# A change to a kernel

A Trainium2 kernel in Tile for eight cores. Each change is traced through the code before it is run; then its result is given, and at the end why.

## The inputs

From the reference program:

~~~python
kernel_name = 'mk_conv_seq_d1_conv_nhwc256_r2_4ada1e'
~~~

The reference program's inputs, by name, type and shape, before any split over the cores:

~~~text
x: bfloat16 [16, 32, 32, 128]
L0_conv_ln_gamma: bfloat16 [128]
L0_conv_ln_beta: bfloat16 [128]
L0_conv_mlp_w1: bfloat16 [32, 4]
L0_conv_mlp_b1: bfloat16 [32]
L0_conv_mlp_w2: bfloat16 [4, 32]
L0_conv_mlp_b2: bfloat16 [4]
L0_conv_in_w: bfloat16 [256, 128]
L0_conv_in_b: bfloat16 [256]
L0_conv_gru_wih_f: bfloat16 [384, 256]
L0_conv_gru_whh_f: bfloat16 [384, 128]
L0_conv_gru_bih_f: bfloat16 [384]
L0_conv_gru_bhh_f: bfloat16 [384]
L0_conv_gru_wih_b: bfloat16 [384, 256]
L0_conv_gru_whh_b: bfloat16 [384, 128]
L0_conv_gru_bih_b: bfloat16 [384]
L0_conv_gru_bhh_b: bfloat16 [384]
L0_conv_out_w: bfloat16 [128, 256]
L0_conv_out_b: bfloat16 [128]
~~~

## The kernel

This version passes the check below.

~~~python
import numpy as np
import ml_dtypes
import concourse.bass as bass
import concourse.tile as tile
from concourse import mybir
from concourse.libnrt import PhysicalAddress, get_dma_mask_from_physical, logical_to_physical_core_id
from contextlib import ExitStack
F32, BF16, F16, I32, I16 = mybir.dt.float32, mybir.dt.bfloat16, mybir.dt.float16, mybir.dt.int32, mybir.dt.int16
AF = mybir.ActivationFunctionType
ALU = mybir.AluOpType
AX = mybir.AxisListType.X
L, K, NCH, G = 16, 20, 64, 2
NG = 70
NC = {"f": 64, "b": 65}
DEL = 14
PIECES = {7: (0, [6, 7]), 9: (1, [4, 5, 8, 9]), 11: (2, [2, 3, 10, 11]), 13: (3, [0, 1, 12, 13]), 15: (4, [14, 15])}
PHI = {
    "f": dict(Rx=(-462, 20), Rq=(-399, 146), Ru=(-182, 177), HNx=(-778, -304), HNq=(-530, -31), HNu=(126, 282), Zx=(-192, -346), Zh=(258, 543), Nx=(828, 909), NI=(990, 1325), r=(-513, -609), z=(261, -404), n=(763, 589), t=(-1384, -1154), q=(-1146, -944), u=(-653, -217), h=(-269, 401)),
    "b": dict(Rx=(20, 286), Rq=(35, 304), Ru=(134, 514), HNx=(-303, 82), HNq=(209, 535), HNu=(338, 573), Zx=(601, -109), Zh=(663, 598), Nx=(1069, 1157), NI=(1136, 1489), r=(-374, -483), z=(470, 335), n=(836, 638), t=(-1347, -1140), q=(-996, -900), u=(-364, 112), h=(347, 427)),
    "o": dict(om0=(400, 1664), om1=(1186, 716), oe0=(800, 694), oe1=(1586, 551)),
}
NEEDS = {
    "Rq": [("Rx", 0), ("q", -1)], "Ru": [("Rq", 0), ("Rx", 0), ("u", -1)], "HNq": [("HNx", 0), ("q", -1)],
    "HNu": [("HNq", 0), ("HNx", 0), ("u", -1)], "Zh": [("Zx", 0), ("h", -1)], "NI": [("Nx", 0), ("t", 0)],
    "r": [("Ru", 0), ("Rx", 0)], "z": [("Zh", 0), ("Zx", 0)], "n": [("NI", 0)], "t": [("HNu", 0), ("HNx", 0), ("r", 0)],
    "q": [("z", 0), ("h", -1)], "u": [("z", 0), ("n", 0)], "h": [("u", 0), ("q", 0)],
    "Rx": [("n", -1)], "Nx": [("r", 0)], "Zx": [("z", -1)], "HNx": [("t", -1)],
}
def input_shard_spec():
    return {"x": (("core_a", "core_b", "hbm"), None, None, None)}
def _consts():
    p = np.arange(128)
    i, row, half = p % 2, p // 4, (p // 2) % 2
    srow = np.zeros((128, 32), np.float32)
    srow[p, row] = 1
    edge = np.zeros((128, 32), np.float32)
    for r in range(1, 31):
        edge[row == r + 1, r] = 1
        edge[row == r - 1, r] = -1
    mask = np.zeros((128, 2, 2, 16), np.float32)
    mask[p, i, half, :] = 1
    R = np.zeros((32, 34), np.float32)
    src = np.clip((np.arange(32, dtype=np.float32) + 0.5) * np.float32(34 / 32) - 0.5, 0, 33)
    i0 = np.floor(src).astype(int)
    i1 = np.minimum(i0 + 1, 33)
    w = src - i0
    R[np.arange(32), i0] += 1 - w
    R[np.arange(32), i1] += w
    P = np.zeros((34, 32), np.float32)
    P[np.arange(1, 33), np.arange(32)] = 1
    P[0, 1] = 1
    P[33, 30] = 1
    AT = np.zeros((128, 32), np.float32)
    AT[:32] = (R @ P).T
    wv = np.full(32, 3.0, np.float32)
    wv[[0, 31]] = 2
    W = np.zeros((128, 32), np.float32)
    W[:32] = np.outer(wv, wv) / 9.0 / 1024.0
    e127 = np.zeros((128, 128), np.float32)
    e127[0, 127] = 1
    pack = np.concatenate([srow, edge, mask.reshape(128, 64), AT, -AT, W], axis=1).astype(np.float32)
    idb = np.concatenate([np.eye(128), e127], axis=1).astype(ml_dtypes.bfloat16)
    return pack, idb
def kernel(tc, ins, outs):
    nc = tc.nc
    x, out = ins["x"], outs[0]
    P = lambda n: ins["L0_conv_" + n]
    pack, idb = _consts()
    packT = nc.inline_tensor(pack, name="c_pack")
    idbT = nc.inline_tensor(idb, name="c_idb")
    V, S, T, GP = nc.vector, nc.scalar, nc.tensor, nc.gpsimd
    PS = bass.MemoryType.PSUM
    fl = lambda ap: ap.rearrange("p a b -> p (a b)")
    with ExitStack() as es:
        per = es.enter_context(tc.tile_pool(name="per", bufs=1))
        wrk = es.enter_context(tc.tile_pool(name="wrk", bufs=3))
        S.preload_act_table(AF.Sqrt)
        xh = per.tile([128, 16, 128], BF16, name="xh")
        xq = x[:, :, :, :].flatten().rearrange("(i c t e) -> i c t e", i=2, c=64, t=16)
        idt = per.tile([128, 256], BF16, name="idt")
        h0_, h1_ = slice(0, 8), slice(8, 16)
        nc.sync.dma_start(out=xh[0:128:2, h0_], in_=xq[0][:, h0_])
        nc.scalar.dma_start(out=xh[1:128:2, h0_], in_=xq[1][:, h0_])
        nc.sync.dma_start(out=idt[:], in_=idbT[:, :])
        nc.scalar.dma_start(out=xh[1:128:2, h1_], in_=xq[1][:, h1_])
        nc.sync.dma_start(out=xh[0:128:2, h1_], in_=xq[0][:, h1_])
        wih, whh, brow = {}, {}, {}
        for d in "fb":
            wih[d] = per.tile([128, 3, 256], BF16, name="wih" + d)
            whh[d] = per.tile([128, 3, 128], BF16, name="whh" + d)
            brow[d] = per.tile([1, 768], BF16, name="brow" + d)
        inw = per.tile([128, 2, 128], BF16, name="inw")
        oww = per.tile([128, 256], BF16, name="oww")
        identb, e127 = idt[:, 0:128], idt[0:1, 128:256]
        cp = per.tile([128, 224], F32, name="cp")
        gcol = per.tile([128, 1], BF16, name="gcol")
        gb = per.tile([128, 2, 128], BF16, name="gb")
        inb = per.tile([128, 2], BF16, name="inb")
        w1 = per.tile([32, 32, 4], BF16, name="w1")
        b1 = per.tile([1, 32], BF16, name="b1")
        w2 = per.tile([32, 4], BF16, name="w2")
        b2 = per.tile([1, 4], BF16, name="b2")
        ob = per.tile([128, 128], BF16, name="ob")
        row = lambda n: P(n)[:].rearrange("(a k) -> a k", a=1)
        with nc.allow_non_contiguous_dma(reason="small parameter rows"):
            GP.dma_start(out=gcol[:], in_=P("ln_gamma")[:].rearrange("(p k) -> p k", k=1))
            nc.scalar.dma_start(out=wih["f"][:], in_=P("gru_wih_f")[:, :].rearrange("(k p) d -> p k d", p=128))
            nc.sync.dma_start(out=wih["b"][:], in_=P("gru_wih_b")[:, :].rearrange("(k p) d -> p k d", p=128))
            nc.sync.dma_start(out=inw[:], in_=P("in_w")[:, :].rearrange("(k p) c -> p k c", p=128))
            GP.dma_start(out=gb[:, 0, :], in_=P("ln_gamma")[:].partition_broadcast(128))
            GP.dma_start(out=gb[:, 1, :], in_=P("ln_beta")[:].partition_broadcast(128))
            GP.dma_start(out=cp[:], in_=packT[:, :])
            for d in "fb":
                nc.sync.dma_start(out=brow[d][:, 0:384], in_=row("gru_bih_" + d))
                nc.sync.dma_start(out=brow[d][:, 384:768], in_=row("gru_bhh_" + d))
            GP.dma_start(out=inb[:], in_=P("in_b")[:].rearrange("(k p) -> p k", p=128))
            GP.dma_start(out=w1[:].rearrange("p a b -> p (a b)"), in_=P("mlp_w1")[:, :].flatten().partition_broadcast(32))
            GP.dma_start(out=w2[:], in_=P("mlp_w2")[:, :].rearrange("a b -> b a"))
            GP.dma_start(out=b2[:], in_=row("mlp_b2"))
            GP.dma_start(out=b1[:], in_=row("mlp_b1"))
            nc.sync.dma_start(out=whh["f"][:], in_=P("gru_whh_f")[:, :].rearrange("(k p) d -> p k d", p=128))
            nc.sync.dma_start(out=whh["b"][:], in_=P("gru_whh_b")[:, :].rearrange("(k p) d -> p k d", p=128))
            nc.sync.dma_start(out=oww[:], in_=P("out_w")[:, :])
            GP.dma_start(out=ob[:], in_=P("out_b")[:].partition_broadcast(128))
        srow, edge, msk = cp[:, 0:32], cp[:, 32:64], cp[:, 64:128].rearrange("p (a b) -> p a b", a=4)
        AT, nAT, Wt = cp[0:32, 128:160], cp[0:32, 160:192], cp[0:32, 192:224]
        WxT, WhT, WhN, wT = {}, {}, {}, {}
        for d in "fb":
            wT[d] = per.tile([128, 2, 384], F16, name="wT" + d)
            WxT[d] = per.tile([128, 512], F16, name="WxT" + d)
            WhT[d] = per.tile([128, 384], F16, name="WhT" + d)
            WhN[d] = per.tile([128, 256], F16, name="WhN" + d)
        sb = lambda nm, shp, dt=F32: per.tile(shp, dt, name=nm)
        WoT = sb("WoT", [128, 2, 128], F16)
        ident16 = sb("ident16", [128, 128], F16)
        ones = sb("ones", [1, 128])
        o32 = sb("o32", [32, 128])
        dgx = sb("dgx", [128, 2, 32])
        xT = sb("xT", [128, 16, 64, G], F16)
        xD = sb("xD", [128, 16, 64, G], F16)
        xS = sb("xS", [128, 16, NG, G], F16)
        xnh = sb("xnh", [128, 16, 128], F16)
        xr = sb("xr", [128, 16, 128], BF16)
        V.memset(xnh[:, :, 127:128], 1.0)
        V.memset(ones[:], 1.0)
        onesb = sb("onesb", [1, 128], BF16)
        V.memset(onesb[:], 1.0)
        V.memset(o32[:], 1.0)
        V.memset(dgx[:], 0.0)
        V.memset(xS[:, :, 0:2, :], 0.0)
        V.memset(xS[:, :, 66:NG, :], 0.0)
        E = mybir.EngineType
        flag = sb("flag", [128, G], I16)
        def mkD(t, n=1, step=1, e=V):
            sl = bass.ds(t, n, step=step) if n > 1 else slice(t, t + 1)
            src_ = xT[:].rearrange("p a (r l h) i -> p l h a r i", r=2, l=16, h=2)[:, sl].bitcast(I32)
            e.tensor_tensor(
                xD[:, sl].rearrange("p l (h a r) i -> p l h a r i", h=2, a=16).bitcast(I32),
                src_, xT[:, sl].rearrange("p l (h a r) i -> p l h a r i", h=2, a=16).bitcast(I32), ALU.bitwise_xor)
        def select(t, n=1, step=1, e=V):
            sl = bass.ds(t, n, step=step) if n > 1 else slice(t, t + 1)
            e.scalar_tensor_tensor(
                xS[:, sl, 2:66, :].bitcast(I32), xD[:, sl].bitcast(I32), flag[:].bitcast(I32), xT[:, sl].bitcast(I32),
                ALU.bitwise_and, ALU.bitwise_xor)
        with tc.tile_pool(name="pp", bufs=3, space=PS) as pp, tc.tile_pool(name="pt", bufs=3, space=PS) as pt, tc.tile_pool(name="pg", bufs=2, space=PS) as pg, tc.manual_schedule(engines={E.PE, E.Activation, E.DVE}):
            X = sb("X", [128, 2, 128])
            X16 = sb("X16", [128, 2, 128], F16)
            xb2 = sb("xb2", [128, 2])
            junk = sb("junk", [128, 128])
            for k2 in range(2):
                GP.tensor_tensor(X[:, k2, :], inw[:, k2, :], gb[:, 0, :], ALU.mult)
                GP.tensor_scalar(X16[:, k2, 0:127], X[:, k2, 0:127], X[:, k2, 127:128], None, ALU.subtract)
            w1c = sb("w1c", [32, 3, 32])
            w2d = sb("w2d", [32, 1, 3])
            b2d = sb("b2d", [1, 1, 3])
            w1h = sb("w1h", [32, 32])
            def small():
                GP.tensor_scalar(w1h[:], w1[:, :, 2], 0.5, None, ALU.mult)
                for q in range(2):
                    GP.tensor_tensor(w1c[:, q, :], w1h[:], w1[:, :, q], ALU.add)
                GP.tensor_copy(w1c[:, 2, :], w1[:, :, 3])
                for src_, dst_, np_ in ((w2, w2d, 32), (b2, b2d, 1)):
                    GP.tensor_tensor(dst_[:, 0, 0:1], src_[:, 1:2], src_[:, 0:1], ALU.subtract)
                    GP.tensor_tensor(dst_[:, 0, 1:3], src_[:, 1:2].to_broadcast([np_, 2]), src_[:, 2:4], ALU.subtract)
            gs_ps = pg.tile([128, 16, 1], F32, name="gs_ps", tag="pg")
            def raw(b):
                ps = pt.tile([128, 4, 128], F32, name="psr", tag="pt")
                for j in range(4):
                    T.matmul(ps[:, j, :], xh[:, b * 4 + j, :], identb, start=True, stop=True)
                S.copy(xr[:, b * 4 : b * 4 + 4, :], ps[:])
            def gam(b):
                for t in range(b * 4, b * 4 + 4):
                    T.matmul(gs_ps[:, t, :], xr[:, t, :], gcol[:], start=True, stop=True)
            pst = {}
            def wtr(d, k2):
                ps = pp.tile([128, 512], F32, name="ps", tag="pp")
                for k3 in range(3):
                    T.matmul(ps[:, k3 * 128 : k3 * 128 + 128], wih[d][:, k3, k2 * 128 : k2 * 128 + 128], identb, start=True, stop=True)
                pst[d, k2] = ps
            def wev(d, k2):
                S.copy(wT[d][:, k2, :], pst[d, k2][:, 0:384])
            def htr(d):
                ps = pst[d, "h"]
                for k3 in range(3):
                    T.matmul(ps[:, k3 * 128 : k3 * 128 + 128], whh[d][:, k3, :], identb, start=True, stop=True)
                di = "fb".index(d)
                T.matmul(ps[:, 384:512], oww[:, di * 128 : di * 128 + 128], identb, start=True, stop=True)
                pst[d, "h"] = ps
            def hev(d):
                S.copy(WhT[d][:], pst[d, "h"][:, 0:384])
            def wxb(d):
                ps = pp.tile([128, 512], F32, name="ps", tag="pp")
                br = brow[d]
                T.matmul(ps[:, 0:384], e127, br[:, 0:384], start=True, stop=False)
                T.matmul(ps[:, 0:256], e127, br[:, 384:640], start=False, stop=False)
                T.matmul(ps[:, 384:512], e127, br[:, 640:768], start=False, stop=False)
                pst[d, "x"] = ps
            def wxm(d):
                ps = pst[d, "x"]
                T.matmul(ps[:, 0:384], X16[:, 0, :], wT[d][:, 0, :], start=False, stop=False)
                T.matmul(ps[:, 0:384], X16[:, 1, :], wT[d][:, 1, :], start=False, stop=True)
            def wxe(d):
                S.copy(WxT[d][:], pst[d, "x"][:])
            zero = sb("zero", [128, 512], BF16)
            V.memset(zero[:], 0.0)
            def warm(n, w):
                ps = pp.tile([128, 512], F32, name="ps", tag="pp")
                for _ in range(n):
                    T.matmul(ps[:, 0:w], zero[:, 0:128], zero[:, 0:w], start=True, stop=True)
            warm(7, 512)
            for b in range(4):
                raw(b)
            st = sb("st", [128, 16, 6])
            for t in range(16):
                V.bn_stats(st[:, t, :], xh[:, t, :])
            wtr("f", 0)
            wtr("f", 1)
            for b in range(4):
                gam(b)
            wtr("b", 0)
            wev("f", 0)
            wev("f", 1)
            wtr("b", 1)
            s2, df, vs, rstd, nmr = (sb(n, [128, 16]) for n in ("s2", "df", "vs", "rstd", "nmr"))
            V.tensor_tensor(df[:], st[:, :, 1], st[:, :, 4], ALU.subtract)
            V.tensor_tensor(vs[:], st[:, :, 2], st[:, :, 5], ALU.add)
            V.tensor_tensor(s2[:], st[:, :, 1], st[:, :, 4], ALU.add)
            V.scalar_tensor_tensor(df[:], df[:], 0.25, df[:], ALU.mult, ALU.mult)
            V.tensor_scalar(vs[:], vs[:], 1.0 / 128, 1e-5, ALU.mult, ALU.add)
            V.tensor_tensor(vs[:], vs[:], df[:], ALU.add)
            S.activation(rstd[:], vs[:], AF.Sqrt)
            S.preload_act_table(AF.Sigmoid)
            gsum = sb("gsum", [128, 1])
            V.tensor_reduce(gsum[:], gb[:, 0, :], AX, ALU.add)
            V.tensor_scalar(gsum[:], gsum[:], -0.5, None, ALU.mult)
            V.tensor_copy(ident16[:], identb)
            wxb("f")
            V.reciprocal(rstd[:], rstd[:])
            gray = sb("gray", [128, 16])
            V.scalar_tensor_tensor(gray[:], s2[:], gsum[:], gs_ps[:, :, 0], ALU.mult, ALU.add)
            V.scalar_tensor_tensor(nmr[:], s2[:], -0.5, rstd[:], ALU.mult, ALU.mult)
            V.scalar_tensor_tensor(gray[:], gray[:], 1.0 / 128, rstd[:], ALU.mult, ALU.mult)
            gx = sb("gx", [128, 4, 16])
            V.tensor_tensor(gx[:], msk, gray[:].rearrange("p (a b) -> p a b", a=1).to_broadcast([128, 4, 16]), ALU.mult)
            gxi = gx[:].rearrange("p (i h) t -> p i (h t)", i=2)
            V.tensor_tensor(dgx[:, :, 1:31], gxi[:, :, 2:32], gxi[:, :, 0:30], ALU.subtract)
            def norm(t, e):
                if e == "a":
                    S.activation(xnh[:, t, 0:127], xh[:, t, 0:127], AF.Identity, bias=nmr[:, t : t + 1], scale=rstd[:, t : t + 1])
                else:
                    (V if e == "v" else GP).tensor_scalar(xnh[:, t, 0:127], xh[:, t, 0:127], rstd[:, t : t + 1], nmr[:, t : t + 1], ALU.mult, ALU.add)
            psx = {}
            def tr(b):
                psx[b] = pt.tile([128, 4, 128], F32, name="psx", tag="pt")
                for j in range(4):
                    T.matmul(psx[b][:, j, :], xnh[:, b * 4 + j, :], ident16[:], start=True, stop=True)
            def ev(b, e, part=(0, 4)):
                o_ = xT[:, b * 4 + part[0] : b * 4 + part[1]].rearrange("p a c i -> p a (c i)")
                (S.copy if e == "a" else V.tensor_copy)(o_, psx[b][:, part[0] : part[1], :])
            D_ps = pg.tile([32, 2, 2, 32], F32, name="D_ps", tag="pg")
            for _ in range(4):
                T.matmul(D_ps[:], zero[:, 0:32], zero[:, 0:128], start=True, stop=True)
            for i in range(2):
                T.matmul(D_ps[:, 1, i, :], gxi[:, i, :], edge, start=True, stop=True)
            T.matmul(D_ps[:, 0, :, :], srow, dgx[:], start=True, stop=True)
            D = sb("D", [32, 2, 2, 32])
            S.activation(D[:], D_ps[:], AF.Abs)
            small()
            for t in (12, 13, 14, 15):
                norm(t, "p")
            wev("b", 0)
            wev("b", 1)
            for t in (4, 5):
                norm(t, "a")
            for t in (0, 1, 2, 3):
                norm(t, "v")
            for k2 in range(2):
                V.tensor_tensor_reduce(junk[:], inw[:, k2, :], gb[:, 1, :], 1.0, 0.0, ALU.mult, ALU.add, xb2[:, k2 : k2 + 1])
            norm(6, "v")
            V.tensor_tensor(X16[:, :, 127], xb2[:], inb[:], ALU.add)
            norm(7, "v")
            norm(8, "v")
            G_ps = pg.tile([32, 6, 32], F32, name="G_ps", tag="pg")
            for _ in range(4):
                T.matmul(G_ps[:], zero[:, 0:32], zero[:, 0:192], start=True, stop=True)
            T.matmul(G_ps[:, 0:2, :], AT, D[:, 0, :, :], start=True, stop=True)
            for i in range(2):
                T.matmul(G_ps[:, 2 + i, :], D[:, 1, i, :], AT, start=True, stop=True)
            for i in range(2):
                T.matmul(G_ps[:, 4 + i, :], AT, D[:, 0, i, :], start=True, stop=False)
                T.matmul(G_ps[:, 4 + i, :], D[:, 1, i, :], nAT, start=False, stop=True)
            tr(0)
            ev(0, "a")
            Gw = sb("Gw", [32, 6, 32])
            V.tensor_tensor(Gw[:], G_ps[:], Wt.rearrange("p (a b) -> p a b", a=1).to_broadcast([32, 6, 32]), ALU.mult)
            norm(9, "v")
            Ssc = sb("Ssc", [32, 6])
            V.tensor_reduce(Ssc[:], Gw[:], AX, ALU.add, apply_absolute_value=True)
            h1_ps = pg.tile([32, G], F32, name="h1_ps", tag="pg")
            T.matmul(h1_ps[:], b1[:], onesb[:, 0:2], start=True, stop=False)
            tr(1)
            wxm("f")
            wxe("f")
            norm(10, "v")
            norm(11, "v")
            ev(1, "v")
            lg_ps = pg.tile([128, G, 3], F32, name="lg_ps", tag="pg")
            T.matmul(lg_ps[:], ones[:], b2d[:].to_broadcast([1, 2, 3]), start=True, stop=False)
            tr(3)
            ev(3, "a")
            for q in range(3):
                T.matmul(h1_ps[:], w1c[:, q, :], Ssc[:, 2 * q : 2 * q + 2], start=False, stop=(q == 2))
            tr(2)
            h1e = sb("h1e", [32, G, 3])
            V.scalar_tensor_tensor(h1e[:], h1_ps[:].rearrange("p (a b) -> p a b", b=1).to_broadcast([32, 2, 3]), 0.0, w2d[:].to_broadcast([32, 2, 3]), ALU.max, ALU.mult)
            T.matmul(lg_ps[:], o32[:], h1e[:], start=False, stop=True)
            ev(2, "a", (0, 2))
            ev(2, "v", (2, 4))
            wxb("b")
            wxm("b")
            wxe("b")
            pw = pg.tile([128, 512], F32, name="pw", tag="pg")
            for _ in range(9):
                T.matmul(pw[:, 0:128], zero[:, 0:128], zero[:, 0:128], start=True, stop=True)
            lgt = sb("lgt", [128, G])
            lgm = sb("lgm", [128, G])
            V.tensor_scalar(lgt[:], lg_ps[:, :, 0], 0.0, -1.0, ALU.is_gt, ALU.mult)
            V.tensor_reduce(lgm[:], lg_ps[:, :, 1:3], AX, ALU.min)
            mkD(1, 2, 11)
            V.scalar_tensor_tensor(flag[:], lgm[:], 0.0, lgt[:], ALU.is_ge, ALU.mult)
            select(1, 2, 11)
            fb, nfb = sb("fb", [128, 1, 2], F16), sb("nfb", [128, 1, 2], F16)
            GP.tensor_scalar(fb[:, 0, :], flag[:], -1.0, None, ALU.mult)
            GP.tensor_scalar(nfb[:, 0, :], flag[:], 1.0, None, ALU.add)
            for t in (14, 15, 11, 2, 10, 3, 9, 4, 8, 5, 7, 6):
                tv = wrk.tile([128, 64, 2], F16, name="tv")
                th = wrk.tile([128, 64, 2], F16, name="th")
                GP.tensor_tensor(th[:], xT[:, t], nfb[:].to_broadcast([128, 64, 2]), ALU.mult)
                GP.tensor_tensor(tv[:].rearrange("p (h a r) i -> p h a r i", h=2, a=16),
                    xT[:].rearrange("p a (r l h) i -> p l h a r i", r=2, l=16, h=2)[:, t],
                    fb[:].rearrange("p (x y z) i -> p x y z i", x=1, y=1).to_broadcast([128, 2, 16, 2, 2]), ALU.mult)
                lastsel = GP.tensor_tensor(xS[:, t, 2:66, :], th[:], tv[:], ALU.add)
        def xsend():
            for arm in tc.SwitchCoreId([mybir.EngineType.Pool], n=128):
                rank = arm.logical % 8
                me = logical_to_physical_core_id(arm.logical, arm.node_id_4, trn_type="TRN2")
                dst = logical_to_physical_core_id(arm.logical - rank, arm.node_id_4, trn_type="TRN2")
                pa_ = PhysicalAddress.from_phys(dst, node_id=arm.node_id_4)
                kw = dict(remote_sem=cc.sems[5], pid=pa_.pnc, routing_id=pa_.rid, dma_engine_mask=get_dma_mask_from_physical(me, dst))
                cc.remote_dma(xha[:, rank, :], xh[:].rearrange("p a b -> p (a b)"), **kw)
                cc.remote_dma(xSa[:, rank, :], xS[:].rearrange("p a b i -> p (a b i)"), **kw)
        def send(pc, ts):
            for arm in tc.SwitchCoreId([mybir.EngineType.Pool, mybir.EngineType.SP], n=128):
                rank = arm.logical % 8
                me = logical_to_physical_core_id(arm.logical, arm.node_id_4, trn_type="TRN2")
                dst = logical_to_physical_core_id(arm.logical - rank, arm.node_id_4, trn_type="TRN2")
                mask = get_dma_mask_from_physical(me, dst)
                pa = PhysicalAddress.from_phys(dst, node_id=arm.node_id_4)
                cc.remote_dma(
                    epc[pc][:, rank, :], ypc[pc][:], remote_sem=cc.sems[pc],
                    pid=pa.pnc, routing_id=pa.rid, dma_engine_mask=mask,
                )
                if rank == 0:
                    inc = sum(
                        bin(get_dma_mask_from_physical(logical_to_physical_core_id(arm.logical + r, arm.node_id_4, trn_type="TRN2"), dst)).count("1")
                        for r in range(8)
                    )
                    cc.wait_inc(cc.sems[pc], inc, acquire=[epc[pc][:]])
                    if pc == 4:
                        cc.wait_inc(cc.sems[5], 2 * inc, acquire=[xha[:], xSa[:]])
                    e = epc[pc][:, :, 0 : PN[pc] * 128].rearrange("p r (t c) -> p r t c", c=128)
                    for i in range(2):
                        for q in range(0, len(ts), 2):
                            nc.sync.dma_start(out=orow[i, :, :, ts[q] : ts[q] + 2, :], in_=e[i:128:2, :, q : q + 2, :])
        H = {d: per.tile([128, 16, 2 * NC[d]], F16, name="H" + d) for d in "fb"}
        PN = [2, 4, 4, 4, 2]
        PW = [256, 512, 512, 512, 258]
        ypc = [per.tile([128, PW[q]], BF16, name="ypc%d" % q) for q in range(5)]
        epc = [per.tile([128, 8, PW[q]], BF16, name="epc%d" % q) for q in range(5)]
        xha = per.tile([128, 8, 16 * 128], BF16, name="xha")
        xSa = per.tile([128, 8, 16 * NG * G], F16, name="xSa")
        HS = {d: per.tile([128, 2 * NC[d]], F16, name="HS" + d) for d in "fb"}
        dif = per.tile([128, 254], F16, name="dif")
        GP.memset(epc[4][:, :, 256:258], 0.0)
        xb = per.tile([128, 16, 128], F32, name="xb")
        orow = out[:, :, :, :].flatten().rearrange("(r i c t e) -> i c r t e", r=8, i=2, c=64, t=16)
        ccs = ExitStack()
        cc = ccs.enter_context(tc.collective(replica_groups=[list(range(8))], shared_outs=[e[:] for e in epc] + [xha[:], xSa[:]], sems=6))
        pa = ccs.enter_context(tc.tile_pool(name="pa", bufs=1, space=PS, reuse_waits="tile"))
        st_ = {}
        OFF = {"R": 0, "Z": 128, "N": 256, "HN": 384}
        WOFF = {"R": 0, "Z": 128, "HN": 256}
        hz = {}
        def xs(d, k):
            blk, t = divmod(k - K if d == "f" else DEL - 1 - (k - K), 16)
            return xS[:, t, 2 + blk : 2 + blk + NC[d], :].rearrange("p c i -> p (c i)")
        def mmx(g, d, k):
            if k >= K + L:
                return
            ti = pa.tile([128, 2 * NC["b"]], F32, name=g + d, tag=("RN" if g in ("R", "N") else g) + d)[:, 0 : 2 * NC[d]]
            st_.setdefault((d, k), {})[g] = ti
            T.matmul(ti, WxT[d][:, OFF[g] : OFF[g] + 128], xs(d, k), start=True, stop=(k == 0 and g != "N"))
        def mmq(g, d, k):
            if 1 < k < K + L:
                o_ = 0 if g == "R" else 128
                T.matmul(st_[d, k][g], WhN[d][:, o_ : o_ + 128], st_[d, k - 1]["q"][:], start=False, stop=False)
        def mmu(g, d, k):
            if 0 < k < K + L:
                T.matmul(st_[d, k][g], WhT[d][:, WOFF[g] : WOFF[g] + 128], st_[d, k - 1]["u"], start=False, stop=True)
        def mmh(d, k):
            if 0 < k < K + L:
                T.matmul(st_[d, k]["Z"], WhT[d][:, 128:256], st_[d, k - 1]["h"], start=False, stop=True)
        def new(nm, d, k):
            ti = wrk.tile([128, 2 * NC[d]], F16, name=nm + d)
            st_[d, k][nm] = ti[:]
            return ti[:]
        def hdst(d, k):
            if k == K - 1:
                st_[d, k]["h"] = HS[d][:]
                return HS[d][:]
            if k < K:
                return new("h", d, k)
            t = (k - K if d == "f" else DEL - 1 - (k - K)) % 16
            st_[d, k]["h"] = H[d][:, t, :]
            return st_[d, k]["h"]
        def a_r(d, k):
            S.activation(new("r", d, k), st_[d, k]["R"], AF.Sigmoid)
        def a_z(d, k):
            S.activation(new("z1", d, k), st_[d, k]["Z"], AF.Sigmoid, scale=-1.0)
        def v_t(d, k):
            V.tensor_tensor(new("tt", d, k), st_[d, k]["HN"], st_[d, k]["r"], ALU.mult)
        def mmi(d, k):
            T.matmul(st_[d, k]["N"], ident16[:], st_[d, k]["tt"], start=False, stop=True)
        def a_n(d, k):
            S.activation(new("n", d, k), st_[d, k]["N"], AF.Tanh)
        def v_q(d, k):
            if k > 0:
                V.scalar_tensor_tensor(new("q", d, k), st_[d, k]["z1"], 1.0, st_[d, k - 1]["h"], ALU.subtract, ALU.mult)
        def v_u(d, k):
            V.tensor_tensor(hdst(d, 0) if k == 0 else new("u", d, k), st_[d, k]["z1"], st_[d, k]["n"], ALU.mult)
            if k == 0:
                st_[d, 0]["u"] = st_[d, 0]["h"]
        def v_h(d, k):
            if k > 0:
                V.tensor_tensor(hdst(d, k), st_[d, k]["u"], st_[d, k]["q"], ALU.subtract)
        TS = {j: (13 - j, j) for j in range(7, 14)}
        TS[15] = (14, 15)
        PC = {j: PIECES[j | 1] for j in TS}
        pys, evs = {}, []
        def op_mm(j, n):
            t = TS[j][n]
            cb = 1 if t >= DEL else 0
            py = pa.tile([128, 2 * NC["b"]], F32, name="py", tag="py%d" % n)[:, 0:128]
            pys[j, n] = py
            if j == 15:
                T.matmul(py, identb, xh[:, t, :], start=True, stop=False)
                T.matmul(py, onesb[:], ob[0:1, :], start=False, stop=False)
            T.matmul(py, H["f"][:, t, :], WoT[:, 0, :], start=j < 15, stop=False)
            T.matmul(py, H["b"][:, t, 2 * cb : 2 * cb + 128], WoT[:, 1, :], start=False, stop=True)
        def op_ev(j, n):
            t = TS[j][n]
            pc, ts = PC[j]
            dst = ypc[pc][:, ts.index(t) * 128 : ts.index(t) * 128 + 128]
            if j < 14:
                yf = wrk.tile([128, 128], F32, name="yf")
                S.copy(yf[:], pys[j, n])
                GP.tensor_tensor(dst, yf[:], xb[:, t, :], ALU.add)
            else:
                S.copy(dst, pys[j, n])
            evs.append(j)
            if evs.count(j) == 2 and j in PIECES:
                send(pc, ts)
        with tc.manual_schedule(engines={E.PE, E.Activation, E.DVE}):
            for d in "fb":
                pst[d, "h"] = pa.tile([128, 512], F32, name="ps", tag="py%d" % "fb".index(d))
            FN = {
                "Rx": lambda d, k: mmx("R", d, k), "Rq": lambda d, k: mmq("R", d, k), "Ru": lambda d, k: mmu("R", d, k),
                "HNx": lambda d, k: mmx("HN", d, k), "HNq": lambda d, k: mmq("HN", d, k), "HNu": lambda d, k: mmu("HN", d, k),
                "Zx": lambda d, k: mmx("Z", d, k), "Zh": mmh, "Nx": lambda d, k: mmx("N", d, k), "NI": mmi,
                "r": a_r, "z": a_z, "n": a_n, "t": v_t, "q": v_q, "u": v_u, "h": v_h,
            }
            queues = {"P": [], "A": [], "V": []}
            for k in range(K + L):
                jp = k - K - 1
                w = int(K + 7 < k)
                for d in "fb":
                    for n, ph in PHI[d].items():
                        queues["V" if n in "tquh" else "A" if n in "rzn" else "P"].append((ph[w] + 1785 * k, n, d, k))
                if jp in TS:
                    for n, ph in PHI["o"].items():
                        queues["P" if n[1] == "m" else "A"].append((ph[w] + 1785 * k, n, "o", k))
            for q in queues.values():
                q.sort(reverse=True)
            done = set()
            def ok(n, d, k):
                if n[:2] == "om":
                    return all((h, d_, k - 1) in done for h in "h" for d_ in "fb")
                if n[:2] == "oe":
                    return ("om" + n[2], "o", k) in done
                return all(k + dk < 0 or (m, d, k + dk) in done for m, dk in NEEDS[n])
            def emit(n, d, k):
                if d == "o":
                    (op_mm if n[1] == "m" else op_ev)(k - K - 1, int(n[2]))
                    return
                if (n, d, k) == ("r", "f", 14):
                    xsend()
                if (n, d) == ("r", "f") and 8 <= k < 22:
                    xi_ = GP.tensor_tensor(xb[:, k - 8, :], xh[:, k - 8, :], ob[:], ALU.add)
                    tc.add_manual_dep(xi_.ins, lastsel.ins.name, mybir.DependencyInfo(mybir.DependencyClass.NoSync, mybir.DependencyReason.DATA), reason="after the selects")
                if (n, d, k) == ("t", "f", 0):
                    for t in (13, 0):
                        mkD(t)
                        select(t)
                FN[n](d, k)
                if (n, d, k) == ("Zx", "f", 0):
                    htr("f")
                if (n, d, k) == ("NI", "f", 0):
                    htr("b")
                if n == "n" and k == 0:
                    hev(d)
                if (n, d) == ("n", "b") and k in (3, 4):
                    d = "fb"[k - 3]
                    S.copy(WoT[:, "fb".index(d), :], pst[d, "h"][:, 384:512])
                if (n, d, k) in (("r", "f", 1), ("n", "b", 1)):
                    d = "f" if n == "r" else "b"
                    S.mul(WhN[d][:].rearrange("p (a b) -> p a b", a=2), WhT[d][:].rearrange("p (a b) -> p a b", a=3)[:, 0:3:2, :], -1.0)
            while any(queues.values()):
                moved = False
                for q in queues.values():
                    while q and ok(*q[-1][1:]):
                        key = q.pop()[1:]
                        emit(*key)
                        done.add(key)
                        moved = True
                assert moved
            op_mm(15, 0)
            op_mm(15, 1)
            V.tensor_tensor(dif[:, 0:126], HS["f"][:, 2:128], H["f"][:, 15, 0:126], ALU.subtract)
            V.tensor_tensor(dif[:, 126:254], HS["b"][:, 0:128], H["b"][:, DEL % 16, 2:130], ALU.subtract)
            V.tensor_reduce(ypc[4][:, 256:258], dif[:].rearrange("p (a b) -> p a b", a=2), AX, ALU.max, apply_absolute_value=True)
            op_ev(15, 0)
            op_ev(15, 1)
        ccs.close()
        gt = sb("gt", [128, 1], F16)
        dmx = sb("dmx", [128, 1])
        one16 = sb("one16", [128, 1], F16)
        cnt = sb("cnt", [1, 1], I32)
        GP.memset(one16[:], 1.0)
        V.tensor_reduce(dmx[:], epc[4][:, :, 256:258], mybir.AxisListType.XY, ALU.max)
        V.tensor_scalar(gt[:], dmx[:], 2.0**-7, None, ALU.is_gt)
        with tc.tile_pool(name="pf", bufs=1, space=PS) as pf:
            cps = pf.tile([1, 1], F32, name="cps")
            T.matmul(cps[:], gt[:], one16[:], start=True, stop=True)
            V.tensor_copy(cnt[:], cps[:])
        bad = nc.values_load(cnt[:], min_val=0, max_val=128)
        with tc.If(bad > 0):
            with tc.tile_pool(name="fb", bufs=1) as fbp, tc.tile_pool(name="fw", bufs=2) as fw:
                hb_at = [(q, n) for q in (1, 2, 3, 0, 4) for n in range(PN[q])]
                eb = [epc[q][:, :, 0 : PN[q] * 128].bitcast(F16).rearrange("p r (t c i) -> p t r c i", t=PN[q], i=2) for q in range(5)]
                hc = {d: fbp.tile([128, 16, 16], F16, name="hc" + d) for d in "fb"}
                xc = {d: fbp.tile([128, 16, 8, 2], F16, name="xc" + d) for d in "fb"}
                xv = xSa[:].rearrange("p r (t c i) -> p t r c i", t=16, c=NG)
                for d in "fb":
                    V.memset(hc[d][:], 0.0)
                for d in "bf":
                    with tc.tile_pool(name="fp" + d, bufs=2, space=PS) as fp, tc.For_i(0, 64, 1) as cv:
                        ci = cv if d == "f" else 63 - cv
                        V.tensor_copy(xc[d][:], xv[:, :, :, bass.ds(ci + 2, 1), :].rearrange("p t r c i -> p t r (c i)"))
                        for t in range(16) if d == "f" else range(15, -1, -1):
                            hp = hc[d][:, (t - 1 if d == "f" else t + 1) % 16, :]
                            xi = xc[d][:, t].rearrange("p r i -> p (r i)")
                            ps_ = {g: fp.tile([128, 16], F32, name="fp" + g + d)[:] for g in ("R", "Z", "N", "HN")}
                            w_ = {n: fw.tile([128, 16], F16, name="fw" + n + d)[:] for n in ("r", "z", "t", "n", "e")}
                            for g in ("R", "Z", "HN"):
                                T.matmul(ps_[g], WxT[d][:, OFF[g] : OFF[g] + 128], xi, start=True, stop=False)
                                T.matmul(ps_[g], WhT[d][:, WOFF[g] : WOFF[g] + 128], hp, start=False, stop=True)
                            S.activation(w_["r"], ps_["R"], AF.Sigmoid)
                            S.activation(w_["z"], ps_["Z"], AF.Sigmoid, scale=-1.0)
                            V.tensor_tensor(w_["t"], ps_["HN"], w_["r"], ALU.mult)
                            T.matmul(ps_["N"], WxT[d][:, 256:384], xi, start=True, stop=False)
                            T.matmul(ps_["N"], ident16[:], w_["t"], start=False, stop=True)
                            S.activation(w_["n"], ps_["N"], AF.Tanh)
                            V.tensor_tensor(w_["e"], w_["n"], hp, ALU.subtract)
                            V.tensor_tensor(w_["e"], w_["e"], w_["z"], ALU.mult)
                            V.tensor_tensor(hc[d][:, t, :], w_["e"], hp, ALU.add)
                        if d == "f":
                            V.tensor_copy(xv[:, :, :, bass.ds(ci + 2, 1), :].rearrange("p t r c i -> p t r (c i)"), hc[d][:].rearrange("p t (r i) -> p t r i", i=2))
                        else:
                            for t, (q, n) in enumerate(hb_at):
                                V.tensor_copy(eb[q][:, n, :, bass.ds(ci, 1), :].rearrange("p r c i -> p r (c i)"), hc[d][:, t, :].rearrange("p (r i) -> p r i", i=2))
                with tc.tile_pool(name="fo", bufs=2, space=PS) as fo:
                    for r in range(8):
                        yo = fw.tile([128, 16, 128], BF16, name="yo")
                        for t in range(16):
                            py = fo.tile([128, 128], F32, name="fpy")
                            q, n = hb_at[t]
                            T.matmul(py[:], xSa[:, r, t * NG * G + 4 : t * NG * G + 132], WoT[:, 0, :], start=True, stop=False)
                            T.matmul(py[:], epc[q][:, r, n * 128 : n * 128 + 128].bitcast(F16), WoT[:, 1, :], start=False, stop=True)
                            yx = fw.tile([128, 128], F32, name="yx")
                            V.tensor_tensor(yx[:], xha[:, r, t * 128 : t * 128 + 128], ob[:], ALU.add)
                            V.tensor_tensor(yo[:, t, :], py[:], yx[:], ALU.add)
                        for i in range(2):
                            nc.sync.dma_start(out=orow[i, :, r], in_=yo[i:128:2])
~~~

## The check

Each version is built for the chip and then run in the instruction-level simulator with its race detector on. The run must end, and the outputs must be finite and agree with the reference within bounds. A version can fail by a data race, a semaphore race, a deadlock, NaN or inf, wrong values, a read of memory that it has not written, or a refusal by the build. The simulator fills memory that was never written with NaN and refuses most reads of bytes that still belong to an earlier tile. Tile gives a tile its slot at its first write; tiles of one tag take their slots in the order in which the code first writes them, while other ready work may be reordered; a deadlock over slots is found when the kernel is built. The race detector takes semaphore waits and drains, with what follows from them, as order. Queue order serves between TensorE's matmuls and transposes, except in the row-tile case below; on another engine it does not order a compute instruction's write after an earlier compute instruction's read, whatever the distance. It also counts as data races, when nothing orders them, two engines on one PSUM bank and 32-partition quadrant, reads included; two matmuls from different row tiles of one tiling mode into one bank and quadrant; and two Pool instructions in which different Q7 cores both read or both write the same 16 partitions, the cores being counted from each operand's start partition. A wait on an engine's compute instruction covers its earlier compute instructions. Most reads of SBUF or PSUM bytes last written under another tensor's name are refused, padding included.

## Change 1, to the kernel above

~~~diff
--- before.py
+++ after.py
@@ -9,7 +9,7 @@
 AF = mybir.ActivationFunctionType
 ALU = mybir.AluOpType
 AX = mybir.AxisListType.X
-L, K, NCH, G = 16, 20, 64, 2
+L, K, NCH, G = 16, 19, 64, 2
 NG = 70
 NC = {"f": 64, "b": 65}
 DEL = 14
@@ -145,8 +145,15 @@
         V.memset(ones[:], 1.0)
         onesb = sb("onesb", [1, 128], BF16)
         V.memset(onesb[:], 1.0)
+        half = sb("half", [1, 1], BF16)
+        h0 = sb("h0", [128, 2])
+        V.memset(half[:], 0.5)
         V.memset(o32[:], 1.0)
         V.memset(dgx[:], 0.0)
+        hst = {d: sb("hst" + d, [128, 2 * NC[d]], F16) for d in "fb"}
+        for d, z0, z1_ in (("f", 0, -(-K // 16) * 2), ("b", 2 * (-(-(1024 - DEL + 1 - K) // 16)), 2 * NC["b"])):
+            V.memset(hst[d][:], 1.0)
+            V.memset(hst[d][:, z0:z1_], 0.0)
         V.memset(xS[:, :, 0:2, :], 0.0)
         V.memset(xS[:, :, 66:NG, :], 0.0)
         E = mybir.EngineType
@@ -182,7 +189,7 @@
                 for src_, dst_, np_ in ((w2, w2d, 32), (b2, b2d, 1)):
                     GP.tensor_tensor(dst_[:, 0, 0:1], src_[:, 1:2], src_[:, 0:1], ALU.subtract)
                     GP.tensor_tensor(dst_[:, 0, 1:3], src_[:, 1:2].to_broadcast([np_, 2]), src_[:, 2:4], ALU.subtract)
-            gs_ps = pg.tile([128, 16, 1], F32, name="gs_ps", tag="pg")
+            gs_ps = pg.tile([128, 18, 1], F32, name="gs_ps", tag="pg")
             def raw(b):
                 ps = pt.tile([128, 4, 128], F32, name="psr", tag="pt")
                 for j in range(4):
@@ -200,14 +207,18 @@
             def wev(d, k2):
                 S.copy(wT[d][:, k2, :], pst[d, k2][:, 0:384])
             def htr(d):
-                ps = pst[d, "h"]
+                ps = pp.tile([128, 512], F32, name="ps", tag="pp")
+                pst[d, "h"] = ps
                 for k3 in range(3):
                     T.matmul(ps[:, k3 * 128 : k3 * 128 + 128], whh[d][:, k3, :], identb, start=True, stop=True)
+            def otr(d):
                 di = "fb".index(d)
-                T.matmul(ps[:, 384:512], oww[:, di * 128 : di * 128 + 128], identb, start=True, stop=True)
-                pst[d, "h"] = ps
-            def hev(d):
-                S.copy(WhT[d][:], pst[d, "h"][:, 0:384])
+                pst[d, "o"] = pa.tile([128, 512], F32, name="ps", tag="py%d" % di)
+                T.matmul(pst[d, "o"][:, 0:128], oww[:, di * 128 : di * 128 + 128], identb, start=True, stop=True)
+            def whn(d):
+                S.mul(WhN[d][:].rearrange("p (a b) -> p a b", a=2), WhT[d][:].rearrange("p (a b) -> p a b", a=3)[:, 0:3:2, :], -1.0)
+            def hev(d, e):
+                (S.copy if e == "a" else V.tensor_copy)(WhT[d][:], pst[d, "h"][:, 0:384])
             def wxb(d):
                 ps = pp.tile([128, 512], F32, name="ps", tag="pp")
                 br = brow[d]
@@ -254,10 +265,14 @@
             V.tensor_reduce(gsum[:], gb[:, 0, :], AX, ALU.add)
             V.tensor_scalar(gsum[:], gsum[:], -0.5, None, ALU.mult)
             V.tensor_copy(ident16[:], identb)
+            for di, d in enumerate("fb"):
+                T.matmul(gs_ps[:, 16 + di, :], brow[d][:, 256:384], onesb[:, 0:1], start=True, stop=False)
+                T.matmul(gs_ps[:, 16 + di, :], brow[d][:, 640:768], half[:], start=False, stop=True)
+            S.activation(h0[:], gs_ps[:, 16:18, 0], AF.Tanh)
             wxb("f")
             V.reciprocal(rstd[:], rstd[:])
             gray = sb("gray", [128, 16])
-            V.scalar_tensor_tensor(gray[:], s2[:], gsum[:], gs_ps[:, :, 0], ALU.mult, ALU.add)
+            V.scalar_tensor_tensor(gray[:], s2[:], gsum[:], gs_ps[:, 0:16, 0], ALU.mult, ALU.add)
             V.scalar_tensor_tensor(nmr[:], s2[:], -0.5, rstd[:], ALU.mult, ALU.mult)
             V.scalar_tensor_tensor(gray[:], gray[:], 1.0 / 128, rstd[:], ALU.mult, ALU.mult)
             gx = sb("gx", [128, 4, 16])
@@ -331,14 +346,21 @@
             for q in range(3):
                 T.matmul(h1_ps[:], w1c[:, q, :], Ssc[:, 2 * q : 2 * q + 2], start=False, stop=(q == 2))
             tr(2)
+            htr("f")
+            htr("b")
             h1e = sb("h1e", [32, G, 3])
             V.scalar_tensor_tensor(h1e[:], h1_ps[:].rearrange("p (a b) -> p a b", b=1).to_broadcast([32, 2, 3]), 0.0, w2d[:].to_broadcast([32, 2, 3]), ALU.max, ALU.mult)
             T.matmul(lg_ps[:], o32[:], h1e[:], start=False, stop=True)
+            for di, d in enumerate("fb"):
+                V.tensor_scalar(hst[d][:], hst[d][:], h0[:, di : di + 1], None, ALU.mult)
             ev(2, "a", (0, 2))
             ev(2, "v", (2, 4))
+            hev("f", "a")
+            hev("b", "a")
             wxb("b")
             wxm("b")
             wxe("b")
+            whn("f")
             pw = pg.tile([128, 512], F32, name="pw", tag="pg")
             for _ in range(9):
                 T.matmul(pw[:, 0:128], zero[:, 0:128], zero[:, 0:128], start=True, stop=True)
@@ -346,13 +368,13 @@
             lgm = sb("lgm", [128, G])
             V.tensor_scalar(lgt[:], lg_ps[:, :, 0], 0.0, -1.0, ALU.is_gt, ALU.mult)
             V.tensor_reduce(lgm[:], lg_ps[:, :, 1:3], AX, ALU.min)
-            mkD(1, 2, 11)
+            mkD(0, 2, 13)
             V.scalar_tensor_tensor(flag[:], lgm[:], 0.0, lgt[:], ALU.is_ge, ALU.mult)
-            select(1, 2, 11)
+            select(0, 2, 13)
             fb, nfb = sb("fb", [128, 1, 2], F16), sb("nfb", [128, 1, 2], F16)
             GP.tensor_scalar(fb[:, 0, :], flag[:], -1.0, None, ALU.mult)
             GP.tensor_scalar(nfb[:, 0, :], flag[:], 1.0, None, ALU.add)
-            for t in (14, 15, 11, 2, 10, 3, 9, 4, 8, 5, 7, 6):
+            for t in (12, 1, 11, 2, 10, 3, 9, 4, 8, 5, 7, 6):
                 tv = wrk.tile([128, 64, 2], F16, name="tv")
                 th = wrk.tile([128, 64, 2], F16, name="th")
                 GP.tensor_tensor(th[:], xT[:, t], nfb[:].to_broadcast([128, 64, 2]), ALU.mult)
@@ -419,16 +441,16 @@
                 return
             ti = pa.tile([128, 2 * NC["b"]], F32, name=g + d, tag=("RN" if g in ("R", "N") else g) + d)[:, 0 : 2 * NC[d]]
             st_.setdefault((d, k), {})[g] = ti
-            T.matmul(ti, WxT[d][:, OFF[g] : OFF[g] + 128], xs(d, k), start=True, stop=(k == 0 and g != "N"))
+            T.matmul(ti, WxT[d][:, OFF[g] : OFF[g] + 128], xs(d, k), start=True, stop=False)
         def mmq(g, d, k):
-            if 1 < k < K + L:
+            if 0 < k < K + L:
                 o_ = 0 if g == "R" else 128
                 T.matmul(st_[d, k][g], WhN[d][:, o_ : o_ + 128], st_[d, k - 1]["q"][:], start=False, stop=False)
         def mmu(g, d, k):
-            if 0 < k < K + L:
+            if k < K + L:
                 T.matmul(st_[d, k][g], WhT[d][:, WOFF[g] : WOFF[g] + 128], st_[d, k - 1]["u"], start=False, stop=True)
         def mmh(d, k):
-            if 0 < k < K + L:
+            if k < K + L:
                 T.matmul(st_[d, k]["Z"], WhT[d][:, 128:256], st_[d, k - 1]["h"], start=False, stop=True)
         def new(nm, d, k):
             ti = wrk.tile([128, 2 * NC[d]], F16, name=nm + d)
@@ -454,15 +476,11 @@
         def a_n(d, k):
             S.activation(new("n", d, k), st_[d, k]["N"], AF.Tanh)
         def v_q(d, k):
-            if k > 0:
-                V.scalar_tensor_tensor(new("q", d, k), st_[d, k]["z1"], 1.0, st_[d, k - 1]["h"], ALU.subtract, ALU.mult)
+            V.scalar_tensor_tensor(new("q", d, k), st_[d, k]["z1"], 1.0, st_[d, k - 1]["h"], ALU.subtract, ALU.mult)
         def v_u(d, k):
-            V.tensor_tensor(hdst(d, 0) if k == 0 else new("u", d, k), st_[d, k]["z1"], st_[d, k]["n"], ALU.mult)
-            if k == 0:
-                st_[d, 0]["u"] = st_[d, 0]["h"]
+            V.tensor_tensor(new("u", d, k), st_[d, k]["z1"], st_[d, k]["n"], ALU.mult)
         def v_h(d, k):
-            if k > 0:
-                V.tensor_tensor(hdst(d, k), st_[d, k]["u"], st_[d, k]["q"], ALU.subtract)
+            V.tensor_tensor(hdst(d, k), st_[d, k]["u"], st_[d, k]["q"], ALU.subtract)
         TS = {j: (13 - j, j) for j in range(7, 14)}
         TS[15] = (14, 15)
         PC = {j: PIECES[j | 1] for j in TS}
@@ -492,7 +510,8 @@
                 send(pc, ts)
         with tc.manual_schedule(engines={E.PE, E.Activation, E.DVE}):
             for d in "fb":
-                pst[d, "h"] = pa.tile([128, 512], F32, name="ps", tag="py%d" % "fb".index(d))
+                otr(d)
+                st_[d, -1] = {"u": hst[d][:], "h": hst[d][:]}
             FN = {
                 "Rx": lambda d, k: mmx("R", d, k), "Rq": lambda d, k: mmq("R", d, k), "Ru": lambda d, k: mmu("R", d, k),
                 "HNx": lambda d, k: mmx("HN", d, k), "HNq": lambda d, k: mmq("HN", d, k), "HNu": lambda d, k: mmu("HN", d, k),
@@ -528,22 +547,15 @@
                     xi_ = GP.tensor_tensor(xb[:, k - 8, :], xh[:, k - 8, :], ob[:], ALU.add)
                     tc.add_manual_dep(xi_.ins, lastsel.ins.name, mybir.DependencyInfo(mybir.DependencyClass.NoSync, mybir.DependencyReason.DATA), reason="after the selects")
                 if (n, d, k) == ("t", "f", 0):
-                    for t in (13, 0):
+                    for t in (14, 15):
                         mkD(t)
                         select(t)
                 FN[n](d, k)
-                if (n, d, k) == ("Zx", "f", 0):
-                    htr("f")
-                if (n, d, k) == ("NI", "f", 0):
-                    htr("b")
-                if n == "n" and k == 0:
-                    hev(d)
                 if (n, d) == ("n", "b") and k in (3, 4):
                     d = "fb"[k - 3]
-                    S.copy(WoT[:, "fb".index(d), :], pst[d, "h"][:, 384:512])
-                if (n, d, k) in (("r", "f", 1), ("n", "b", 1)):
-                    d = "f" if n == "r" else "b"
-                    S.mul(WhN[d][:].rearrange("p (a b) -> p a b", a=2), WhT[d][:].rearrange("p (a b) -> p a b", a=3)[:, 0:3:2, :], -1.0)
+                    S.copy(WoT[:, "fb".index(d), :], pst[d, "o"][:, 0:128])
+                if (n, d, k) == ("r", "f", 0):
+                    whn("b")
             while any(queues.values()):
                 moved = False
                 for q in queues.values():
~~~

### Trace

1. The hunks in order.
 - K goes from 20 to 19.
 - New SBUF tiles in `per`: `half` [1,1] BF16, `h0` [128,2] F32, `hstf` [128,128] and `hstb` [128,130] F16, set by VectorE memsets.
 - `gs_ps` grows from 16 to 18 columns (tag pg).
 - `htr` takes a pp tile. `otr` takes a pa tile, tag py0 or py1. `whn` becomes a helper, and `hev(d)` becomes `hev(d, e)`.
 - Four K=1 matmuls write `gs_ps` columns 16 and 17; a Tanh reads them; `gray` reads 0:16.
 - `htr`, the `hst` scaling, `hev` and `whn("f")` move into the prologue.
 - The select order becomes 0,13, then Pool 12,1,11,2,...
 - `mmx`, `mmq`, `mmu`, `mmh`, `v_q`, `v_u` and `v_h` lose their k == 0 cases.
 - The main block calls `otr` first and seeds `st_[d, -1]`; emit hooks change.

2. Does xs stay in range with K = 19? For f, k=0 gives divmod(-19,16) = (-2,13), columns 0..63. For b, k=0 gives 13+19 = 32 = (2,0), columns 4..68 of 70. Last trip k=34: f is 15 = (0,15), b is -2 = (-1,14), columns 1..65. All lie in xS, whose pads 0:2 and 66:70 are memset.

3. Is each t selected before it is read? k=0 reads t=13 (f) and t=0 (b): `select(0, 2, 13)` writes exactly these. k=1 reads 14 and 15, k=2 reads 15 and 14, written at the ("t","f",0) hook. The P queue is emitted in phase order: NI f 0 at 990 needs t f 0, and the first k=1 reads come later (HNx f 1 at 1007, Rx f 1 at 1323, HNx b 1 at 1482). So writes are traced before reads. k=3 reads 0 and 13, already done; k=4 reads 1 and 12, first in the Pool list. The union 0,13,14,15,12,1,11,2,10,3,9,4,8,5,7,6 is all sixteen.

4. Are the zeroed columns of hst the right ones? f: -19//16 = -2, so z1_ = 4, chunks 0 and 1. Chunk 1 starts at 16-19 = -3, still padding; chunk 2 starts at 13, valid. b: 1024-14+1-19 = 992, 992/16 = 62, so z0 = 124 and chunks 62..64 are zero. Chunk 62 starts at 16*62+32 = 1024, one past the end; chunk 61 at 1008, valid. In padding even the ones row of xS is zero, so n = 0 and h stays 0 until the first real step. The counts fit.

5. The h0 matmuls: lhsT `brow[d][:, 256:384]` is [1,128], rhs `onesb[:, 0:1]` is [1,1], output [128,1]. brow 0:384 is bih and 640:768 is the n part of bhh, so the sum is bih_n + 0.5 bhh_n. Does start=True on column 17 harm column 16? The Trainium skill's PSUM page says it clears bits over the bank, not data. Column 16's second matmul has been issued by then, and the gam columns accumulate nothing more. No sum is lost.

6. Bank conflict on gs_ps: ScalarE reads 16:18 and VectorE reads 0:16 of one bank, a collision even for two reads. Both reads are of one tile, and Tile serializes any same-bank pair of two engines within a tensor, so a wait is generated. PE's next use of that pg slot is `G_ps`, traced after both readers.

7. pp slots, three of them: warm 0, wtr f0 1, f1 2, b0 0, b1 1, wxb f 2, htr f 0, htr b 1, wxb b 2. htr f waits for wev("b",0), htr b for wev("b",1), wxb b for wxe("f"); all three stand earlier in the text on ScalarE. Do those depend on a later PE instruction? wev b needs wtr b; wxe f needs wxm f, which precedes tr(3). No cycle.

8. ScalarE order is ev(2,"a"), hev f, hev b, wxe b, whn f. hev needs htr, which PE issues before lg; wxe b needs wxm b, which needs only wT and X16. PE's lg matmul now sits behind htr and so behind the whh load; that costs time only.

9. `otr` is the first PE work of the main block and writes the py0 and py1 slots. The banks come from closed pools, whose users (hev, ev, lgt/lgm, wxe) are all traced earlier and need nothing from the main block. The WoT copies at n b 3 and 4 read columns 0:128, all written; the next py tile is op_mm at j=7, k = 27. The tile is free by then.

10. Recurrence at k=0: mmu adds WhT·hst to R and HN, with stop=True; mmh does so for Z; mmq skips k=0, so h0 enters once as u. N is closed by mmi. v_q(0) reads `st_[d, -1]["h"]`, v_u makes u, v_h writes h = u - q. At k=1 mmq reads q(0), whose NEEDS entry orders emission. Who writes WhN by then? f in the prologue, b after r f 0; Rq b 1 has phase 1820, behind NI f 0 and so after that hook. WhT is full before Ru 0. Every name has a writer.

11. hst itself: memset 1.0, memset zero range, then an in-place `tensor_scalar` by an F32 [128,1] pointer, legal for VectorE; Tile tracks these overlaps. In-place writing precedes every PE read. Tanh comes after the Sigmoid preload; the Trainium skill lists tanh in that set.

12. Space: about 0.6 KiB added. Persistent tiles come to about 175 KB, wrk about 15 KB and the fallback about 10 KB, some 12 KB short of the usable 208 KiB. PSUM: still 3+3+2 banks, then 8 tags.

13. Values: one step fewer, but a closer start than zero. `dif` compares HS at k=18 with H at the neighbouring chunk's end; f compares columns 2:128 with t=15, b with t = 14, both independent of K. Above 2^-7 the exact fallback runs, and it uses neither K nor hst. The remaining piece indices run from k-K-1 = 7..13 at k = 27..33, as needed.

14. Weighing: no certain or possible fault was found. The riskiest new access is the shared gs_ps bank read by ScalarE and VectorE, closed by both reads being of one tile that Tile serializes. Next is the moved htr in pp, closed by the earlier wev and wxe lines. The version should run to the end with values within bounds.

Verdict before the run: it passes the check (chance of passing: 86 in 100).

### Result

The version passed the check.

## Why change 1 passed

A near version read memory that it had not written, or went out of bounds:

~~~text
concourse.bass_interp.WorkerFailure: Worker process crashed during simulation: 1 (exit code 1), 2 (exit code 1), 3 (exit code 1), 4 (exit code 1), 5 (exit code 1), 6 (exit code 1), 7 (exit code 1), 8 (exit code 1)
Worker 1 raised RuntimeError: Attempt to read data for sbuf tensor WhNf_148 (id: 28) accessed memory that's uninitialized
(The other workers' errors are in this exception's `raised`, and on stderr.)
~~~

From that version to this one (the hunks that bear on the fault; 5 others are left out):

~~~diff
--- before.py
+++ after.py
@@ -213,23 +216,6 @@
                 pst[d, "o"] = pa.tile([128, 512], F32, name="ps", tag="py%d" % di)
                 T.matmul(pst[d, "o"][:, 0:128], oww[:, di * 128 : di * 128 + 128], identb, start=True, stop=True)
-            def start_state():
-                hb = pp.tile([128, 3, 2], F32, name="ps", tag="pp")
-                one = onesb[:, 0:1]
-                for di, d in enumerate("fb"):
-                    for g in range(3):
-                        o_ = hb[:, g, di : di + 1]
-                        lo = (0, 256, 256)[g]
-                        if g < 2:
-                            for k2 in range(2):
-                                T.matmul(o_, wT[d][:, k2, lo : lo + 128], X16[:, k2, 127:128], start=(k2 == 0), stop=False)
-                            T.matmul(o_, brow[d][:, lo : lo + 128], one, start=False, stop=(g == 1))
-                        if g != 1:
-                            T.matmul(o_, brow[d][:, 384 + lo : 512 + lo], one, start=(g == 2), stop=True)
-                r0, n0, h0 = (sb(n, [128, 2]) for n in ("r0", "n0", "h0"))
-                S.activation(r0[:], hb[:, 0, :], AF.Sigmoid)
-                S.copy(n0[:], hb[:, 1, :])
-                for di in range(2):
-                    S.activation(h0[:, di : di + 1], hb[:, 2, di : di + 1], AF.Tanh, bias=n0[:, di : di + 1], scale=r0[:, di : di + 1])
-                return h0
+            def whn(d):
+                S.mul(WhN[d][:].rearrange("p (a b) -> p a b", a=2), WhT[d][:].rearrange("p (a b) -> p a b", a=3)[:, 0:3:2, :], -1.0)
             def hev(d, e):
                 (S.copy if e == "a" else V.tensor_copy)(WhT[d][:], pst[d, "h"][:, 0:384])
@@ -359,17 +347,19 @@
                 T.matmul(h1_ps[:], w1c[:, q, :], Ssc[:, 2 * q : 2 * q + 2], start=False, stop=(q == 2))
             tr(2)
+            htr("f")
+            htr("b")
             h1e = sb("h1e", [32, G, 3])
             V.scalar_tensor_tensor(h1e[:], h1_ps[:].rearrange("p (a b) -> p a b", b=1).to_broadcast([32, 2, 3]), 0.0, w2d[:].to_broadcast([32, 2, 3]), ALU.max, ALU.mult)
             T.matmul(lg_ps[:], o32[:], h1e[:], start=False, stop=True)
-            htr("b")
             for di, d in enumerate("fb"):
                 V.tensor_scalar(hst[d][:], hst[d][:], h0[:, di : di + 1], None, ALU.mult)
-            hev("f", "v")
             ev(2, "a", (0, 2))
             ev(2, "v", (2, 4))
+            hev("f", "a")
             hev("b", "a")
             wxb("b")
             wxm("b")
             wxe("b")
+            whn("f")
             pw = pg.tile([128, 512], F32, name="pw", tag="pg")
             for _ in range(9):
@@ -565,7 +555,6 @@
                     d = "fb"[k - 3]
                     S.copy(WoT[:, "fb".index(d), :], pst[d, "o"][:, 0:128])
-                if (n, d, k) in (("r", "f", 1), ("n", "b", 1)):
-                    d = "f" if n == "r" else "b"
-                    S.mul(WhN[d][:].rearrange("p (a b) -> p a b", a=2), WhT[d][:].rearrange("p (a b) -> p a b", a=3)[:, 0:3:2, :], -1.0)
+                if (n, d, k) == ("r", "f", 0):
+                    whn("b")
             while any(queues.values()):
                 moved = False
~~~

The easiest place to break was the first read of `WhN`. The change lets `mmq` run at `0 < k`, so `Rq` and `HNq` read `WhN[d]` already at k=1. The starting kernel had `1 < k`, so its fills after ("r","f",1) and ("n","b",1) came before the first read at k=2.

The near version kept those fills. By `NEEDS`, `r` needs `Ru` and `Ru` needs `Rq` of the same k, so ("Rq","f",1) is always emitted before ("r","f",1). Its matmul therefore reads `WhNf` before any write, and the message names `WhNf_148` as uninitialized. The b fill, after ("n","b",1), had the same fault; no message names it.

Here `whn("f")` stands in the prologue after `hev("f", "a")`, and `whn("b")` follows ("r","f",0). `Rq` b 1 needs `q` b 0, which needs `z` b 0; in the A queue `z` b 0 (470) stands behind `r` f 0 (-513). So both fills are traced before their reads, and Tile adds the waits. The rule, no read of bytes never written, comes from the check and the message; the emission order comes from the code.

The trace in hindsight. Step 10 decided it: "Who writes WhN by then? f in the prologue, b after r f 0". Its phase 1820 (35 + 1785) and the `NI` f 0 link recount correctly.

Step 8, "wxm b needs only wT and X16", is false: it also accumulates onto the tile that `wxb("b")` wrote, whose slot step 7 traces to `wxe("f")`. Step 12, "the fallback about 10 KB", is low: `fw` takes 9856 bytes and `hc` with `xc` 2048, 11904 in all. Step 1 errs twice: `h0` gets no memset, its first write being the Tanh, and `mmq` does not lose its k == 0 case, its guard only moving from `1 < k` to `0 < k`, as step 10 says. None of these changes the outcome.

The pass settles for the checker the shared-bank reads of `gs_ps` in step 6, which leaned on Tile's same-tensor serialization, the pp slots of step 7 and the build's space; on a chip these are not run.

To carry over. When a recurrence's start changes so that a guarded matmul runs one step earlier, find the first read of each derived weight again, and check by the dependency table and the queue order that the hook filling it is emitted before that read.
